# Transformer layer with causal attention, cross-attention, self-attention and routed expert feed-forward

A Trainium2 kernel in raw Bass, and a series of changes to it. Each change is traced through the code, then its result is given.

The kernel runs one transformer layer over 32 sequences of 56 tokens, handled as 16 tiles of 112 rows. After a projection stage and a causal recurrence over the 56 steps, three software pipelines `body_a`, `body_b` and `body_c` compute the first attention, cross-attention over a 1500-row context and a second self-attention, each with layer normalisation. A last stage weighs eight experts and accumulates them in `acc`. Each engine runs its own instruction stream inside one block, and all order between streams comes from counting semaphores raised when an instruction or load completes. The eight banks of the PSUM tensor `ps` are shared by the tensor, scalar and vector engines, so many of these semaphores exist to keep two engines out of one bank.

## The inputs

The reference program's inputs, by name, type and shape:

~~~text
x: float32 [32, 56, 128]
ctx_1024: float32 [32, 1500, 128]
L0_attn_Wq: float32 [128, 128]
L0_attn_Wk: float32 [128, 128]
L0_attn_Wv: float32 [128, 128]
L0_attn_Wo: float32 [128, 128]
L0_attn_Ww1: float32 [128, 8]
L0_attn_Ww2: float32 [8, 128]
L0_attn_Wb: float32 [128, 16]
L0_attn_Wf: float32 [128, 16]
L0_attn_delta: float32 [16]
L0_xattn_Wq: float32 [128, 128]
L0_xattn_bq: float32 [128]
L0_xattn_Wk: float32 [128, 128]
L0_xattn_bk: float32 [128]
L0_xattn_Wv: float32 [128, 128]
L0_xattn_bv: float32 [128]
L0_ffn_ln1_g: float32 [128]
L0_ffn_ln1_b: float32 [128]
L0_ffn_w_qkv: float32 [128, 384]
L0_ffn_b_qkv: float32 [384]
L0_ffn_w_o: float32 [128, 128]
L0_ffn_b_o: float32 [128]
L0_ffn_ln2_g: float32 [128]
L0_ffn_ln2_b: float32 [128]
L0_ffn_gate_w: float32 [128, 8]
L0_ffn_gate_b: float32 [8]
L0_ffn_W1: float32 [8, 128, 512]
L0_ffn_b1: float32 [8, 512]
L0_ffn_W2: float32 [8, 512, 128]
L0_ffn_b2: float32 [8, 128]
~~~

## The kernel

This version passes the check below. Parts that the changes do not touch are left out, as marked.

~~~python
from contextlib import ExitStack
import concourse.bass as bass
from concourse import mybir
F32 = mybir.dt.float32
ALU = mybir.AluOpType
ACT = mybir.ActivationFunctionType
AX = mybir.AxisListType
NB, NS, D, H = 32, 56, 128, 16
HD = D // H
NT = NB // 2
TP = 2 * NS
NTOK = NB * NS
CH = 4
CW = NTOK // CH
T8 = 8
NK = NS // T8
GB = NB // CH
HB = NB // 2
NCTX = 1500
NCC = 12
CR = NCTX // NCC
QP = 120
NE, FF = 8, 4 * D
FC = FF // 128
NEG = -1.0e30
EPS = 1e-05
SCALE_HD = float(HD) ** -0.5
SCALE_D = float(D) ** -0.5
def live(j, n):
    return not isinstance(j, int) or 0 <= j < n
def past(j, r):
    return not isinstance(j, int) or j >= r
def pipeline(eng, n, skew, lo, unroll, body):
    for i in range(lo):
        body(i, i % unroll)
    with eng.Fori(lo // unroll, n // unroll, 1) as r:
        for u in range(unroll):
            body(r * unroll + u, u)
    for i in range(n, n + skew):
        body(i, i % unroll)
def build(nc, a, out):
    ctx = ExitStack()
    with ctx:
        def sb(name, shape):
            return ctx.enter_context(nc.sbuf_tensor(name, shape, F32))
        def sem(name):
            return ctx.enter_context(nc.semaphore(name))
        ps = ctx.enter_context(nc.psum_tensor("ps", [128, 8, 512], F32))
# ... lines 49 to 69 left out
        BVR, BOR, GBR = rows_b[:, 0:D], rows_b[:, D:2 * D], rows_b[:, 2 * D:]
# ... lines 71 to 83 left out
            def __init__(self, name, size):
                self.t, self.size = sb(name, [128, size]), size
                self.at = 0
            def take(self, n):
                self.at += n
                assert self.at <= self.size, (self.at, self.size)
                return self.t[:, self.at - n:self.at]
            def restart(self, at=0):
                self.at = at
# ... lines 93 to 99 left out
        E = R2.take(NK * NB * NS).rearrange("p (k n) -> p k n", k=NK)
# ... lines 101 to 157 left out
        def tok(t):
            return t[:, :].rearrange("p (b n) -> p b n", n=NS)
        block = ctx.enter_context(nc.Block())
        @block.sync
        def _(sp):
            sp.dma_start(res[:, :, :], xflat).then_inc(s_x, 16)
            for t, n in ((wq, "Wq"), (wk, "Wk"), (ww1, "Ww1"), (ww2, "Ww2"), (wv, "Wv"), (wo, "Wo")):
                sp.dma_start(t[:, :], a["L0_attn_" + n]).then_inc(s_w1, 16)
            sp.dma_start(wbf[:, 0:H], a["L0_attn_Wb"]).then_inc(s_w1, 16)
            sp.dma_start(wbf[:, H:2 * H], a["L0_attn_Wf"]).then_inc(s_w1, 16)
            sp.dma_start(delta[:, :], a["L0_attn_delta"].rearrange("(h o) -> h o", o=1).broadcast_to([H, HD]).rearrange("h (d o) -> h d o", o=1)).then_inc(s_w1, 16)
            X, F = "L0_xattn_", "L0_ffn_"
            for t, n in ((xw[:, 0, :], X + "Wq"), (xw[:, 1, :], X + "Wv"), (xw[:, 2, :], X + "Wk"), (wqkv[:, :], F + "w_qkv"),
                         (w_o[:, :], F + "w_o"), (gate_w[:, :], F + "gate_w"), (b2_nat[:, :], F + "b2")):
                sp.dma_start(t, a[n]).then_inc(s_w2, 16)
            sp.dma_start(b1_nat[:, :], a[F + "b1"].rearrange("e (c f) -> (e c) f", f=128)).then_inc(s_w2, 16)
            bqkv = a[F + "b_qkv"].rearrange("(s d o) -> s d o", s=3, o=1)
            for t, v in ((BQ, a[X + "bq"]), (BK, a[X + "bk"]), (G1, a[F + "ln1_g"]), (B1, a[F + "ln1_b"]), (FQ, bqkv[0]),
                         (FK, bqkv[1]), (FV, bqkv[2]), (G2, a[F + "ln2_g"]), (B2, a[F + "ln2_b"])):
                sp.dma_start(t, v if len(v.shape) == 2 else v.rearrange("(d o) -> d o", o=1)).then_inc(s_w2, 16)
            for lo, v in ((0, a[X + "bv"]), (D, a[F + "b_o"]), (2 * D, a[F + "gate_b"])):
                sp.dma_start(rows[:, lo:lo + v.shape[0]], v.rearrange("(o d) -> o d", o=1)).then_inc(s_w2, 16)
            ctx_v = a["ctx_1024"].rearrange("(i two) (p c) d -> i p two (c d)", two=2, c=NCC)
            sp.wait_ge(s_S, 2 * NS)
            sp.wait_ge(s_K, 2 * (NS - 1))
            for i in range(4):
                sp.dma_start(ctxr[0:CR, i], ctx_v[i]).then_inc(b_ctx[i], 16)
            with sp.Fori(1, NT // 4, 1) as r:
                for u in range(4):
                    sp.wait_ge(b_pv, r * 4 + u - 3)
                    sp.wait_ge(s_S, 2 * NS)
                    sp.dma_start(ctxr[0:CR, u], ctx_v[r * 4 + u]).then_inc(b_ctx[u], 16)
            w1_v = a[F + "W1"]
            w2_v = a[F + "W2"].rearrange("e (c f) d -> e f c d", f=128)
            def expert(e, u):
                sp.dma_start(w1r[:, u, :], w1_v[e]).then_inc(m_w[u], 16)
                sp.dma_start(w2r[:, u], w2_v[e]).then_inc(m_w[u], 16)
            expert(0, 0)
            expert(1, 1)
            with sp.Fori(1, NE // 2, 1) as r:
                for u in range(2):
                    e = r * 2 + u
                    sp.wait_ge(m_w[u], 32)
                    sp.wait_ge(m_hid, (e - 1) * (CH * FC))
                    sp.wait_ge(m_out, (e - 1) * CH)
                    expert(e, u)
            oflat = out.rearrange("b n d -> (b n) d").rearrange("(i p) d -> p i d", p=TP)
            sp.wait_ge(f_y, NT)
            sp.dma_start(oflat, acc[:, :, :]).then_inc(s_out, 16)
            sp.wait_ge(s_out, 16)
        NW1 = 9 * 16
        NW2 = 20 * 16
        def stat(u, lo, n=1, rows=TP):
            return small[0:rows, u % 4, lo:lo + n]
        ST1, MV1, LN1, RS1, ST2, MV2, LN2, RS2 = 0, 6, 8, 9, 10, 16, 18, 19
        MX, QB, M2, NBI, DEN, RDN, HMX, HSM, HRI = 20, 21, 22, 23, 24, 25, 26, 42, 58
        @block.gpsimd
        def _(pool):
            links = [0]
            def link(ins):
                links[0] += 1
                ins.then_inc(s_link, 1)
                pool.wait_ge(s_link, links[0])
# ... lines 221 to 255 left out
            K, Q = tok(kT), tok(qT)
            pool.wait_ge(s_dve0, 4)
            for t in range(NS):
                W = T8 * (t // T8 + 1)
                for half in range(2):
# ... lines 261 to 263 left out
                    if t >= 2:
                        pool.wait_ge(s_S, 2 * (t - 2) + half + 1)
                    o = Tq[:, half, t % 2, 0:HB * W].rearrange("p (b j) -> p b j", j=W)
                    nc.gpsimd.tensor_tensor(o, K[:, bs, 0:W], Q[:, bs, t:t + 1].broadcast_to([128, HB, W]),
                                            ALU.mult).then_inc(s_Tq, 1)
            pool.wait_ge(s_S, 2 * NS)
            pool.wait_ge(s_K, 2 * (NS - 1))
            pool.memset(vpa, 0.0).then_inc(a_zero, 1)
            pool.wait_ge(a_zero, 1)
            pool.wait_ge(s_vev, 2)
            pool.wait_ge(s_rinv, NK)
            pool.wait_ge(s_prep_ev, 4)
            def body_a(i, u):
                if live(i, NT):
# ... lines 278 to 297 left out
            def body_b(i, u):
                if live(i, NT):
                    pool.wait_ge(b_qxe, CH)
                    if past(i, 2):
                        pool.wait_ge(b_qt, i - 1)
                    nc.gpsimd.tensor_copy(qxs[:, u % 2, :], qx[:, bass.ts(i, TP)]).then_inc(b_qxs, 1)
                j = i - 4
                if live(j, NT):
                    x2 = stage[0:TP, u % 4, 1, :]
                    pool.wait_ge(b_x2, j + 1)
                    nc.gpsimd.tensor_tensor(res[:, bass.ds(j, 1), :].rearrange("p i d -> p (i d)"), x2, BOR, ALU.add).then_inc(b_rb, 1)
                    nc.gpsimd.tensor_copy(x2n[:, bass.ds(j, 1), :].rearrange("p i d -> p (i d)"), x2).then_inc(b_rb, 1)
# ... lines 310 to 312 left out
            def body_c(i, u):
                if live(i, NT):
                    pool.wait_ge(b_hte, NT)
                    if past(i, 4):
                        pool.wait_ge(c_qkv, i - 3)
                    nc.gpsimd.tensor_copy(hs[:, u % 4, :, :].rearrange("p b (r n) -> p b r n", r=2),
                                          xT[:, bass.ts(i, TP)].rearrange("p (b n) -> p b n", b=2).unsqueeze(2)
                                          .broadcast_to([128, 2, 2, NS])).then_inc(c_hs, 1)
                j = i - 4
                if live(j, NT):
                    pool.wait_ge(c_y, j + 1)
                    pool.wait_ge(b_rb, 2 * NT)
                    nc.gpsimd.tensor_tensor(acc[:, bass.ds(j, 1), :].rearrange("p i d -> p (i d)"), stage[0:TP, u % 4, 0, :],
                                            x2n[:, bass.ds(j, 1), :].rearrange("p i d -> p (i d)"), ALU.add).then_inc(c_acc, 1)
                j = i - 1
                if live(j, NT):
                    pool.wait_ge(c_ri, j + 1)
                    p = pf[0:QP, (u - 1) % 2, :].rearrange("p (h j) -> p h j", h=H)
                    nc.gpsimd.tensor_tensor(p, p, stat(u - 1, HRI, H, QP).unsqueeze(2).broadcast_to([QP, H, NS]),
                                            ALU.mult).then_inc(c_nrm, 1)
                j = i - 5
                if live(j, NT):
                    pool.wait_ge(c_hte, j + 1)
                    nc.gpsimd.tensor_copy(xT[:, bass.ts(j, TP)], h2s[:, (u - 5) % 4, :]).then_inc(c_hx, 1)
            pipeline(pool, NT, 6, 8, 4, body_c)
        @block.scalar
        def _(act):
            def chunk(t, c):
                return t[:, c * CW:(c + 1) * CW]
# ... lines 342 to 357 left out
            for c in range(CH):
                act.wait_ge(s_pe0, 21 + c)
                nc.scalar.activation(chunk(bwT, c), ps[:, 4 + c, 0:CW], ACT.Exp, scale=-1.0).then_inc(s_ev0, 1)
            act.wait_ge(s_const, 1)
            for c in range(CH):
                act.wait_ge(s_pe0, 25 + c)
                nc.scalar.activation(chunk(tmpB, c), ps[:, c, 0:CW], ACT.Ln, bias=eps_ww[:, :]).then_inc(s_ev0, 1)
            act.wait_ge(s_ev0, 28)
            nc.scalar.activation(tmpB[:, :], tmpB[:, :], ACT.Exp, scale=-0.5).then_inc(s_act0, 1)
            act.wait_ge(s_dve0, 4)
            act.wait_ge(s_w1, NW1)
            for c in range(CH):
                act.wait_ge(s_pe0, 29 + c)
                nc.scalar.activation(chunk(fcT, c), ps[:, 4 + c, 0:CW], ACT.Identity, bias=delta[:, :]).then_inc(s_ev0, 1)
            act.wait_ge(s_ev0, 32)
            nc.scalar.activation(tmpA[:, :], fcT[:, :], ACT.Abs).then_inc(s_act0, 1)
            act.wait_ge(s_act0, 2)
            nc.scalar.activation(tmpA[:, :], tmpA[:, :], ACT.Exp, scale=-1.0).then_inc(s_act0, 1)
            act.wait_ge(s_act0, 3)
            nc.scalar.activation(tmpA[:, :], tmpA[:, :], ACT.Ln, bias=1.0).then_inc(s_act0, 1)
            for k in range(NK):
                W = T8 * (k + 1)
                act.wait_ge(s_sub, k + 1)
                e = E[:, k, :].rearrange("p (b j) -> p b j", j=NS)[:, :, 0:W]
                nc.scalar.activation(e, e, ACT.Exp).then_inc(s_exp, 1)
            def body_a(i, u):
                if live(i, NT):
                    act.wait_ge(a_tr, i + 1)
                    if past(i, 2):
                        act.wait_ge(a_pv, i - 1)
                    nc.scalar.copy(paT[0:TP, u % 2, :],
                                   ps[0:TP, 2 * (u % 2):2 * (u % 2) + 2, :].rearrange("p b n -> p (b n)")[:, 0:NK * 128])\
                        .then_inc(a_pt, 1)
                j = i - 2
                if live(j, NT):
                    act.wait_ge(a_mv, j + 1)
                    nc.scalar.activation(stat(u - 2, LN1), stat(u - 2, MV1 + 1), ACT.Ln, bias=eps_ln[0:TP, :]).then_inc(a_ln, 1)
                    act.wait_ge(a_ln, j + 1)
                    nc.scalar.activation(stat(u - 2, RS1), stat(u - 2, LN1), ACT.Exp, scale=-0.5).then_inc(a_rs, 1)
                j = i - 1
                if live(j, NT):
                    act.wait_ge(a_pv, j + 1)
                    if past(j, 2):
                        act.wait_ge(a_wo, j - 1)
                    nc.scalar.copy(oTa[:, (u - 1) % 2, :], ps[:, 4 + (u - 1) % 2, 0:TP]).then_inc(a_o, 1)
                j = i - 3
                if live(j, NT):
                    act.wait_ge(a_xt, j + 1)
                    nc.scalar.copy(xT[:, bass.ts(j, TP)], ps[:, 7, 0:TP]).then_inc(a_xe, 1)
            pipeline(act, NT, 3, 8, 4, body_a)
            for c in range(CH):
                act.wait_ge(b_qx, c + 1)
                nc.scalar.activation(chunk(qx, c), ps[:, c, 0:CW], ACT.Identity, bias=BQ).then_inc(b_qxe, 1)
            def body_b(i, u):
                if live(i, NT):
                    act.wait_ge(b_qt, i + 1)
                    if past(i, 2):
                        act.wait_ge(b_sc, i - 1)
                    nc.scalar.copy(qts[:, u % 2, :], ps[:, 7, 0:TP]).then_inc(b_qte, 1)
                for q in (0, 2, 4):
                    if live(i, NT):
                        act.wait_ge(b_ct, 6 * i + q + 1)
                        b, t = q // 3, q % 3
                        nc.scalar.copy(cT[:, u % 2, b * NCTX + t * 4 * CR:b * NCTX + (t + 1) * 4 * CR],
                                       ps[:, 3, 0:4 * CR]).then_inc(b_cta, 1)
                    j = i - 4
                    if q == 2 and live(j, NT):
                        act.wait_ge(b_ont, j + 1)
                        if past(j, 2):
                            act.wait_ge(b_wv, j - 1)
                        nc.scalar.copy(oxT[:, u % 2, :].rearrange("p (b n) -> p b n", b=2),
                                       ps[:, 7, 128:256].rearrange("p (b n) -> p b n", b=2)[:, :, 0:NS]).then_inc(b_one, 1)
                j = i - 1
                if live(j, NT):
                    act.wait_ge(b_nb, j + 1)
                    if past(j, 2):
                        act.wait_ge(b_ptr, 3 * (j - 1))
                    nc.scalar.activation(px[0:QP, (u - 1) % 2, :].rearrange("p (t n) -> p t n", t=3), ps[0:QP, 0:3, 0:4 * CR],
                                         ACT.Exp, bias=stat(u - 1, NBI, 1, QP), scale=SCALE_D,
                                         accum_out=stat(u - 1, DEN, 1, QP)).then_inc(b_exp, 1)
                j = i - 4
                if live(j, NT):
                    act.wait_ge(b_mv, j + 1)
                    nc.scalar.activation(stat(u - 4, LN1), stat(u - 4, MV1 + 1), ACT.Ln, bias=eps_ln[0:TP, :]).then_inc(b_ln, 1)
                    act.wait_ge(b_ln, j + 1)
                    nc.scalar.activation(stat(u - 4, RS1), stat(u - 4, LN1), ACT.Exp, scale=-0.5).then_inc(b_rs, 1)
                    act.wait_ge(b_mv2, j + 1)
                    nc.scalar.activation(stat(u - 4, LN2), stat(u - 4, MV2 + 1), ACT.Ln, bias=eps_ln[0:TP, :]).then_inc(b_ln2, 1)
                    act.wait_ge(b_ln2, j + 1)
                    nc.scalar.activation(stat(u - 4, RS2), stat(u - 4, LN2), ACT.Exp, scale=-0.5).then_inc(b_rs2, 1)
                j = i - 5
                if live(j, NT):
                    act.wait_ge(s_w2, NW2)
                    act.wait_ge(b_ht, j + 1)
                    nc.scalar.activation(xT[:, bass.ts(j, TP)], ps[:, 7, 384:384 + TP], ACT.Identity, bias=B1,
                                         scale=G1).then_inc(b_hte, 1)
            pipeline(act, NT, 5, 8, 4, body_b)
            def body_c(i, u):
                if live(i, NT):
                    act.wait_ge(c_qkv, i + 1)
                    if past(i, 2):
                        act.wait_ge(c_sc, i - 1)
                    nc.scalar.activation(qs[:, u % 2, :], ps[:, 0, 0:TP], ACT.Identity, bias=FQ).then_inc(c_q, 1)
                j = i - 4
                if live(j, NT):
                    act.wait_ge(c_mv, j + 1)
                    nc.scalar.activation(stat(u - 4, LN1), stat(u - 4, MV1 + 1), ACT.Ln, bias=eps_ln[0:TP, :]).then_inc(c_ln, 1)
                    act.wait_ge(c_ln, j + 1)
                    nc.scalar.activation(stat(u - 4, RS1), stat(u - 4, LN1), ACT.Exp, scale=-0.5).then_inc(c_rs, 1)
                j = i - 2
                if live(j, NT):
                    act.wait_ge(c_ptr, j + 1)
                    if past(j, 2):
                        act.wait_ge(c_pv, j - 1)
                    nc.scalar.copy(pfT[0:TP, u % 2, :].rearrange("p (k n) -> p k n", k=2), ps[0:TP, 5:7, 0:4 * QP]).then_inc(c_pte, 1)
                j = i - 1
                if live(j, NT):
                    act.wait_ge(c_sub, j + 1)
                    p = pf[0:QP, (u - 1) % 2, :]
                    nc.scalar.activation(p, p, ACT.Exp, scale=SCALE_HD).then_inc(c_exp, 1)
                j = i - 5
                if live(j, NT):
                    act.wait_ge(c_ht, j + 1)
                    if past(j, 4):
                        act.wait_ge(c_gt, j - 3)
                        act.wait_ge(c_hx, j - 3)
                    nc.scalar.activation(h2s[:, (u - 5) % 4, :], ps[:, 7, 256:256 + TP], ACT.Identity, bias=B2,
                                         scale=G2).then_inc(c_hte, 1)
                j = i - 3
                if live(j, NT):
                    act.wait_ge(c_pv, j + 1)
                    if past(j, 2):
                        act.wait_ge(c_wo, j - 1)
                    nc.scalar.activation(ofT[:, (u - 3) % 2, :], ps[:, 7, 0:TP], ACT.Identity, bias=FV).then_inc(c_o, 1)
            pipeline(act, NT, 6, 8, 4, body_c)
            act.wait_ge(m_link, 12)
            nc.scalar.activation(gs[:, 4, :], gs[:, 4, :], ACT.Exp).then_inc(m_e, 1)
            def relu(e, u):
                for c in range(CH):
                    n = e * CH + c
                    for f in range(FC):
                        act.wait_ge(s_prep_ev, 4)
                        if f == 0 and past(n, 2):
                            act.wait_ge(m_out, n - 1)
                        act.wait_ge(m_hid, n * FC + f + 1)
                        nc.scalar.activation(hid[:, c % 2, f, :], ps[:, f, 0:CW], ACT.Relu,
                                             bias=b1T[:, bass.ds(e * FC + f, 1)]).then_inc(m_relu, 1)
            pipeline(act, NE, 0, 2, 2, relu)
            act.wait_ge(f_mv, NT)
            nc.scalar.activation(gs[:, 1, :], gt[:, 1, :, 1], ACT.Ln, bias=eps_ln[0:TP, :]).then_inc(f_ln, 1)
            act.wait_ge(f_ln, 1)
            nc.scalar.activation(gs[:, 2, :], gs[:, 1, :], ACT.Exp, scale=-0.5).then_inc(f_rs, 1)
        @block.vector
        def _(dve):
# ... lines 512 to 533 left out
            for j in range(2):
                dve.wait_ge(s_v, j + 1)
                dve.tensor_copy(v_nat[:, 8 * j:8 * j + 8, :].rearrange("p (c i) d -> p c (i d)", c=2),
                                ps[0:TP, 2 * j:2 * j + 2, :]).then_inc(s_vev, 1)
            dve.wait_ge(s_prep, 1)
            dve.tensor_copy(xwqT[:, :], ps[:, 4, 0:D]).then_inc(s_prep_ev, 1)
            dve.tensor_copy(xwvT[:, :], ps[:, 4, D:2 * D]).then_inc(s_prep_ev, 1)
            dve.tensor_copy(b1T[:, :], ps[:, 4, 2 * D:2 * D + NE * FC]).then_inc(s_prep_ev, 1)
            dve.tensor_copy(rows_b[:, :], ps[0:TP, 5, 0:2 * D + NE]).then_inc(s_prep_ev, 1)
            dve.wait_ge(s_fct, 1)
            dve.tensor_copy(fct8[:, :, :], ps[:, 7, 0:NB * NK].rearrange("p (b k) -> p b k", k=NK)).then_inc(s_fct8, 1)
            def step_T(t, half):
                bs = slice(half * HB, (half + 1) * HB)
                if t >= 2:
                    dve.wait_ge(s_K, 2 * (t - 2) + half + 1)
                dve.tensor_tensor(Tw[:, half, 0:HB * t].rearrange("p (b j) -> p b j", j=t), K[:, bs, 0:t],
                                  Wv[:, bs, t:t + 1].broadcast_to([128, HB, t]), ALU.mult).then_inc(s_T, 1)
            def softmax_logits(k):
                W = T8 * (k + 1)
                e = E[:, k, :].rearrange("p (b j) -> p b j", j=NS)
                if k == 0:
                    dve.wait_ge(s_const, 3)
                    dve.wait_ge(s_fct8, 1)
                dve.wait_ge(s_S, 2 * T8 * (k + 1))
                dve.tensor_tensor(e[:, :, 0:W].rearrange("p (c b) j -> p c b j", c=CH),
                                  ps[:, 4:8, 0:GB * W].rearrange("p c (b j) -> p c b j", j=W),
# ... lines 560 to 569 left out
            def softmax_sum(k):
                W = T8 * (k + 1)
                e = E[:, k, :].rearrange("p (b j) -> p b j", j=NS)
                dve.wait_ge(s_exp, k + 1)
                dve.tensor_reduce(rowsum[:, k, :], e[:, :, 0:W], AX.X, ALU.add).then_inc(s_sum, 1)
                dve.wait_ge(s_sum, k + 1)
                dve.reciprocal(rinv[:, k, :], rowsum[:, k, :]).then_inc(s_rinv, 1)
# ... lines 577 to 598 left out
            softmax_sum(NK - 1)
            def body_a(i, u):
                j = i - 2
                if live(j, NT):
                    y, x1 = stage[0:TP, (u - 2) % 4, 0, :], stage[0:TP, (u - 2) % 4, 1, :]
                    dve.wait_ge(a_wo, j + 1)
                    dve.tensor_tensor(y, ps[0:TP, 6, 0:D], res[:, bass.ds(j, 1), :].rearrange("p i d -> p (i d)"), ALU.add).then_inc(a_y, 1)
                    dve.wait_ge(a_y, j + 1)
                    dve.bn_stats(stat(u - 2, ST1, 6), y).then_inc(a_st, 1)
                    dve.wait_ge(s_vev, 2)
                    dve.wait_ge(a_st, j + 1)
                    dve.bn_aggr(stat(u - 2, MV1, 2), stat(u - 2, ST1, 6)).then_inc(a_mv, 1)
                    dve.wait_ge(a_rs, j + 1)
                    if past(j, 4):
                        dve.wait_ge(a_rb, j - 3)
                    dve.tensor_scalar(x1, y, stat(u - 2, MV1), stat(u - 2, RS1), ALU.subtract, ALU.mult).then_inc(a_x1, 1)
            pipeline(dve, NT, 3, 8, 4, body_a)
            def body_b(i, u):
                if live(i, NT):
                    dve.wait_ge(b_qte, i + 1)
                    dve.tensor_copy(stat(u, QB, 1, QP), ps[0:QP, 7, TP:TP + 1]).then_inc(b_qb, 1)
                    for q in (1, 3, 5):
                        dve.wait_ge(b_ct, 6 * i + q + 1)
                        if q == 1 and past(i, 2):
                            dve.wait_ge(b_sc, i - 1)
                        b, t = q // 3, q % 3
                        dve.tensor_copy(cT[:, u % 2, b * NCTX + t * 4 * CR:b * NCTX + (t + 1) * 4 * CR],
                                        ps[:, 4, 0:4 * CR]).then_inc(b_ctd, 1)
                j = i - 1
# ... lines 628 to 635 left out
                                      ALU.subtract, ALU.mult).then_inc(b_nb, 1)
                y, x2, h = (stage[0:TP, u % 4, k, :] for k in range(3))
                for r in range(3):
                    j = i - 4
                    if r == 0 and live(j, NT):
                        dve.wait_ge(b_wv, j + 1)
                        dve.tensor_tensor(y, ps[0:TP, 7, 256:384], res[:, bass.ds(j, 1), :].rearrange("p i d -> p (i d)"), ALU.add).then_inc(b_y, 1)
                        dve.wait_ge(b_y, j + 1)
                        dve.bn_stats(stat(u, ST1, 6), y).then_inc(b_st, 1)
                        dve.wait_ge(s_vev, 2)
                        dve.wait_ge(b_st, j + 1)
                        dve.bn_aggr(stat(u, MV1, 2), stat(u, ST1, 6)).then_inc(b_mv, 1)
                    if r == 1 and live(j, NT):
                        dve.wait_ge(b_rs, j + 1)
                        if past(j, 4):
                            dve.wait_ge(b_rb, 2 * (j - 3))
                        dve.tensor_scalar(x2, y, stat(u, MV1), stat(u, RS1), ALU.subtract, ALU.mult).then_inc(b_x2, 1)
                        dve.wait_ge(b_x2, j + 1)
                        dve.bn_stats(stat(u, ST2, 6), x2).then_inc(b_st2, 1)
                        dve.wait_ge(s_vev, 2)
                        dve.wait_ge(b_st2, j + 1)
                        dve.bn_aggr(stat(u, MV2, 2), stat(u, ST2, 6)).then_inc(b_mv2, 1)
                    if r == 2 and live(j, NT):
                        dve.wait_ge(b_rs2, j + 1)
                        if past(j, 4):
                            dve.wait_ge(b_ht, j - 3)
                        dve.tensor_scalar(h, x2, stat(u, MV2), stat(u, RS2), ALU.subtract, ALU.mult).then_inc(b_h, 1)
                    j = i - 2
                    if live(j, NT):
                        dve.wait_ge(b_ptr, 3 * j + r + 1)
                        if r == 0 and past(j, 2):
                            dve.wait_ge(b_pv, j - 1)
                        dve.tensor_copy(pxT[0:CR, u % 2, r * 4 * QP:(r + 1) * 4 * QP], ps[0:CR, 5, 0:4 * QP]).then_inc(b_pte, 1)
# ... lines 669 to 674 left out
                    if past(j, 2):
                        dve.wait_ge(b_ont, j - 1)
                    dve.tensor_scalar(onx[:, (u - 3) % 2, :], ps[0:QP, 6, 0:D], stat(u - 3, RDN, 1, QP), None,
                                      ALU.mult).then_inc(b_on, 1)
            pipeline(dve, NT, 5, 8, 4, body_b)
            dve.wait_ge(c_zero, 1)
            dve.wait_ge(b_rb, 2 * NT)
            def body_c(i, u):
                if live(i, NT):
                    dve.wait_ge(c_q, i + 1)
                    if past(i, 2):
                        dve.wait_ge(c_sc, i - 1)
                    dve.scalar_tensor_tensor(km[:, u % 2, :, :], ps[:, 0, TP:2 * TP].unsqueeze(1).broadcast_to([128, 4, TP]), FK,
                                             quad_mask[:, :].unsqueeze(2).broadcast_to([128, 4, TP]), ALU.add, ALU.mult)\
                        .then_inc(c_km, 1)
                    if past(i, 4):
                        dve.wait_ge(c_pv, i - 3)
                    dve.tensor_tensor(vpf[0:TP, u % 4, :, :].rearrange("p b (k c) -> p b k c", c=48)[:, :, :, 0:2 * HD],
                                      ps[0:TP, 0, 2 * TP:2 * TP + 2 * D].rearrange("p (b k c) -> p b k c", b=2, c=2 * HD),
                                      half_mask[:, :].unsqueeze(1).unsqueeze(1).broadcast_to([TP, 2, 8, 2 * HD]),
                                      ALU.mult).then_inc(c_vp, 1)
                j = i - 4
                y, h = stage[0:TP, u % 4, 0, :], stage[0:TP, u % 4, 2, :]
                if live(j, NT):
                    dve.wait_ge(c_wo, j + 1)
                    if past(j, 4):
                        dve.wait_ge(c_acc, j - 3)
                    dve.tensor_tensor(y, ps[0:TP, 7, 128:256], res[:, bass.ds(j, 1), :].rearrange("p i d -> p (i d)"), ALU.add).then_inc(c_y, 1)
                    dve.wait_ge(c_y, j + 1)
                    dve.bn_stats(stat(u, ST1, 6), y).then_inc(c_st, 1)
                    dve.wait_ge(s_vev, 2)
                    dve.wait_ge(c_st, j + 1)
                    dve.bn_aggr(stat(u, MV1, 2), stat(u, ST1, 6)).then_inc(c_mv, 1)
                j = i - 1
                p = pf[0:QP, (u - 1) % 2, :]
                if live(j, NT):
                    sc = ps[0:QP, 1:5, 0:4 * NS].rearrange("p g (h j) -> p g h j", j=NS)
                    dve.wait_ge(c_sc, j + 1)
                    dve.tensor_reduce(stat(u - 1, HMX, H, QP).rearrange("p (g h) -> p g h", g=4), sc, AX.X, ALU.max).then_inc(c_mx, 1)
                    dve.wait_ge(c_mx, j + 1)
                    if past(j, 2):
                        dve.wait_ge(c_ptr, j - 1)
                    dve.tensor_tensor(p.rearrange("p (g h j) -> p g h j", g=4, j=NS), sc,
                                      stat(u - 1, HMX, H, QP).rearrange("p (g h) -> p g h", g=4).unsqueeze(3)
                                      .broadcast_to([QP, 4, 4, NS]), ALU.subtract).then_inc(c_sub, 1)
                j = i - 4
                if live(j, NT):
                    dve.wait_ge(c_rs, j + 1)
                    if past(j, 4):
                        dve.wait_ge(c_ht, j - 3)
                    dve.tensor_scalar(h, y, stat(u, MV1), stat(u, RS1), ALU.subtract, ALU.mult).then_inc(c_h, 1)
                j = i - 1
                if live(j, NT):
                    dve.wait_ge(c_exp, j + 1)
                    dve.tensor_reduce(stat(u - 1, HSM, H, QP), p.rearrange("p (h j) -> p h j", j=NS), AX.X, ALU.add).then_inc(c_sum, 1)
                    dve.wait_ge(c_sum, j + 1)
                    dve.reciprocal(stat(u - 1, HRI, H, QP), stat(u - 1, HSM, H, QP)).then_inc(c_ri, 1)
                j = i - 6
                if live(j, NT):
                    dve.wait_ge(c_gt, j + 1)
                    dve.tensor_tensor(lg[:, bass.ds(j, 1), :].rearrange("p i d -> p (i d)"), ps[0:TP, 7, 384:384 + NE], GBR, ALU.add).then_inc(c_lg, 1)
            pipeline(dve, NT, 6, 8, 4, body_c)
            links = [0]
            def link(ins):
                links[0] += 1
                ins.then_inc(m_link, 1)
                dve.wait_ge(m_link, links[0])
            dve.wait_ge(c_lg, NT)
            def wide(x):
                return x.unsqueeze(2).broadcast_to([TP, NT, NE])
            iota_w = iota8[:, :].unsqueeze(1).broadcast_to([TP, NT, NE])
            eq, val, one1, l2, one2 = (gt[:, k, :, :] for k in range(5))
            def largest(logits, top, one):
                link(dve.tensor_reduce(top, logits, AX.X, ALU.max))
                link(dve.tensor_tensor(eq, logits, wide(top), ALU.is_equal))
                link(dve.scalar_tensor_tensor(val, eq, -float(NE), iota_w, ALU.mult, ALU.add))
                link(dve.tensor_reduce(gs[:, 5, :], val, AX.X, ALU.min))
                link(dve.tensor_tensor(one, val, wide(gs[:, 5, :]), ALU.is_equal))
# ... lines 753 to 773 left out
            def weigh(e, u):
                for c in range(CH):
                    n = e * CH + c
                    dve.wait_ge(m_out, n + 1)
                    if past(n, CH):
                        dve.wait_ge(m_acc, 4 * (n - 3))
                    for k in range(4):
                        t = acc[:, 4 * c + k, :]
                        dve.scalar_tensor_tensor(t, ps[0:TP, 4 + c % 2, k * D:(k + 1) * D],
                                                 ew[:, 4 * c + k, bass.ds(e, 1)], t, ALU.mult, ALU.add).then_inc(m_acc, 1)
# ... lines 784 to 799 left out
        def _(pe):
# ... lines 801 to 806 left out
            def project(first, w, src, bank, need):
                for c in range(CH):
                    pe.wait_ge(s_ev0, need + c)
                    pe.matmul(ps[0:w.shape[1], bank + c, 0:CW], w, src[0:w.shape[0], c * CW:(c + 1) * CW],
                              start=True, stop=True).then_inc(s_pe0, 1)
# ... lines 812 to 828 left out
            pe.wait_ge(s_ev0, 32)
            pe.wait_ge(s_w2, NW2)
            pe.transpose(ps[:, 4, 0:D], xw[:, 0, :], ident[:, :])
            pe.transpose(ps[:, 4, D:2 * D], xw[:, 1, :], ident[:, :])
            pe.transpose(ps[:, 4, 2 * D:2 * D + NE * FC], b1_nat[:, :], ident[0:NE * FC, 0:NE * FC])
            pe.matmul(ps[0:TP, 5, 0:2 * D + NE], ones_row[:, :], rows[:, :], start=True, stop=True).then_inc(s_prep, 1)
            F = fcT[:, :].rearrange("p (b k t) -> p b k t", k=NK, t=T8)
# ... lines 836 to 839 left out
            pe.wait_ge(s_fct8, 1)
            pe.wait_ge(s_prep_ev, 4)
            pe.wait_ge(s_vev, 2)
            def reduce_U(t, half):
                pe.wait_ge(s_T, 2 * (t - 1) + half + 1)
                for c in range(2):
                    mm = pe.matmul(ps[:, 2 * half + c, 0:GB * t], blockones[:, :],
                                   Tw[:, half, c * GB * t:(c + 1) * GB * t], start=True, stop=True)
                mm.then_inc(s_U, 1)
            def reduce_S(t, half):
# ... lines 850 to 857 left out
                for c in range(2):
                    mm = pe.matmul(ps[:, 4 + 2 * half + c, 0:GB * W], head_win[:, (7 - t % T8) * H:(15 - t % T8) * H],
                                   Tq[:, half, t % 2, c * GB * W:(c + 1) * GB * W],
                                   start=False, stop=(t % T8 == T8 - 1))
                mm.then_inc(s_S, 1)
            for t in range(NS):
                for half in range(2):
# ... lines 865 to 910 left out
            def body_b(i, u):
                v = u % 2
                if live(i, NT):
                    pe.wait_ge(b_qxs, i + 1)
                    if not isinstance(i, int) or i >= 6:
                        pe.wait_ge(b_hte, i - 5)
                    pe.matmul(ps[:, 7, 0:TP], xw[:, 2, :], qxs[:, v, :], start=True, stop=True)
                    for b in range(2):
                        mm = pe.matmul(ps[64 * b:64 * b + NS, 7, TP:TP + 1], qxs[:, v, b * NS:(b + 1) * NS], BK,
                                       start=True, stop=True)
                    mm.then_inc(b_qt, 1)
                for q in range(6):
                    b, t = q // 3, q % 3
# ... lines 924 to 935 left out
                    if live(j, NT):
                        if q == 0:
                            pe.wait_ge(b_cta, 3 * (j + 1))
                            pe.wait_ge(b_ctd, 3 * (j + 1))
                            pe.wait_ge(b_qte, j + 1)
                            if past(j, 1):
                                pe.wait_ge(b_exp, j)
                        w = (u - 1) % 2
                        mm = pe.matmul(ps[64 * b:64 * b + NS, t, 0:4 * CR], qts[:, w, b * NS:(b + 1) * NS],
                                       cT[:, w, b * NCTX + t * 4 * CR:b * NCTX + (t + 1) * 4 * CR], start=True, stop=True)
                        if q == 5:
                            mm.then_inc(b_sc, 1)
                    j = i - 4
                    if q == 2 and live(j, NT):
                        pe.wait_ge(b_on, j + 1)
                        if live(i, NT):
                            pe.wait_ge(b_qte, i + 1)
                            pe.wait_ge(b_qb, i + 1)
                        else:
                            pe.wait_ge(b_hte, i - 5)
                        pe.transpose(ps[:, 7, 128:128 + QP], onx[:, v, :], ident[0:QP, 0:QP]).then_inc(b_ont, 1)
                for r in range(3):
                    j = i - 2
                    if live(j, NT):
                        pe.wait_ge(b_exp, j + 1)
                        if r > 0 or past(j, 1):
                            pe.wait_ge(b_pte, 3 * j + r)
                        for k in range(4):
# ... lines 964 to 981 left out
                    j = i - 4
                    if r == 0 and live(j, NT):
                        pe.wait_ge(b_one, j + 1)
                        pe.matmul(ps[0:TP, 7, 256:384], oxT[:, v, :], xwvT[:, :], start=True, stop=True).then_inc(b_wv, 1)
                    j = i - 5
                    if r == 1 and live(j, NT):
                        pe.wait_ge(b_h, j + 1)
                        if live(i - 4, NT):
                            pe.wait_ge(b_y, i - 3)
                        elif past(j, 1):
                            pe.wait_ge(b_hte, j)
                        pe.transpose(ps[:, 7, 384:384 + TP], stage[0:TP, (u - 5) % 4, 2, :], ident[0:TP, 0:TP]).then_inc(b_ht, 1)
            pipeline(pe, NT, 5, 8, 4, body_b)
            def body_c(i, u):
                v = u % 2
                if live(i, NT):
                    pe.wait_ge(c_hs, i + 1)
                    if past(i, 1):
                        pe.wait_ge(c_q, i)
                        pe.wait_ge(c_km, i)
                        pe.wait_ge(c_vp, i)
# ... lines 1003 to 1005 left out
                    for b in range(2):
                        mm = pe.matmul(ps[0:TP, 0, 2 * TP + b * D:2 * TP + (b + 1) * D], hs[:, u % 4, b, :], wqkv[:, 2 * D:3 * D],
                                       start=True, stop=True)
                    mm.then_inc(c_qkv, 1)
                j = i - 4
                if live(j, NT):
# ... lines 1012 to 1014 left out
                if live(j, NT):
                    w = (u - 1) % 2
                    pe.wait_ge(c_q, j + 1)
                    pe.wait_ge(c_km, j + 1)
                    if past(j, 1):
# ... lines 1020 to 1085 left out
            def second(n, c, w):
                pe.wait_ge(m_relu, FC * n)
                if past(n, 3):
                    pe.wait_ge(m_acc, 4 * (n - 2))
                for k in range(4):
                    for f in range(FC):
                        mm = pe.matmul(ps[0:TP, 4 + c % 2, k * D:(k + 1) * D], hid[:, c % 2, f, k * TP:(k + 1) * TP],
                                       w2r[:, w, f, :], start=(f == 0), stop=(f == FC - 1))
                mm.then_inc(m_out, 1)
            def experts(e, u):
                for c in range(CH):
                    n = e * CH + c
                    if c == 0:
                        pe.wait_ge(m_w[u], 16 * (e - u) + 32)
                    for f in range(FC):
                        if past(n, 1):
                            pe.wait_ge(m_relu, FC * (n - 1) + f + 1)
                        pe.matmul(ps[:, f, 0:CW], w1r[:, u, f * 128:(f + 1) * 128], xT[:, c * CW:(c + 1) * CW],
                                  start=True, stop=True).then_inc(m_hid, 1)
                    if past(n, 1):
                        second(n, (c - 1) % CH, u if c else 1 - u)
            pipeline(pe, NE, 0, 2, 2, experts)
            second(NE * CH, CH - 1, 1)
_INS = ["x", "ctx_1024"] + ["L0_attn_" + n for n in ("Wq", "Wk", "Wv", "Wo", "Ww1", "Ww2", "Wb", "Wf", "delta")] + \
# ... lines 1110 to 1112 left out
def kernel(**inputs):
# ... lines 1114 to 1119 left out
    for name in _INS:
        v = _np.ascontiguousarray(inputs[name])
        arrays["in_" + name] = v
        args[name] = nc.dram_tensor("in_" + name, v.shape, _mybir.dt.from_np(v.dtype), kind="ExternalInput").ap()
    o = nc.dram_tensor("out_0", (NB, NS, D), _mybir.dt.float32, kind="ExternalOutput").ap()
# ... lines 1125 to 1128 left out
~~~

## The check

Each version is built for the chip and then run in the instruction-level simulator with its race detector on. The run must end, and the outputs must be finite and agree with the reference within bounds. A version can fail by a data race (a PSUM bank conflict among them), a semaphore race, a deadlock, NaN or inf, wrong values, a read of memory that it has not written, or a refusal by the build. The simulator fills memory that was never written with NaN and refuses most reads of bytes that still belong to an earlier tile.

## Change 1, to the kernel above

~~~diff
--- before.py
+++ after.py
@@ -197,9 +197,9 @@
             with sp.Fori(1, NE // 2, 1) as r:
                 for u in range(2):
                     e = r * 2 + u
-                    sp.wait_ge(m_w[u], 32)
                     sp.wait_ge(m_hid, (e - 1) * (CH * FC))
                     sp.wait_ge(m_out, (e - 1) * CH)
+                    sp.wait_ge(m_w[u], 32)
                     expert(e, u)
             oflat = out.rearrange("b n d -> (b n) d").rearrange("(i p) d -> p i d", p=TP)
             sp.wait_ge(f_y, NT)
@@ -447,7 +447,6 @@
                     nc.scalar.activation(stat(u - 4, RS2), stat(u - 4, LN2), ACT.Exp, scale=-0.5).then_inc(b_rs2, 1)
                 j = i - 5
                 if live(j, NT):
-                    act.wait_ge(s_w2, NW2)
                     act.wait_ge(b_ht, j + 1)
                     nc.scalar.activation(xT[:, bass.ts(j, TP)], ps[:, 7, 384:384 + TP], ACT.Identity, bias=B1,
                                          scale=G1).then_inc(b_hte, 1)
@@ -495,10 +494,9 @@
             def relu(e, u):
                 for c in range(CH):
                     n = e * CH + c
+                    if past(n, 2):
+                        act.wait_ge(m_out, n - 1)
                     for f in range(FC):
-                        act.wait_ge(s_prep_ev, 4)
-                        if f == 0 and past(n, 2):
-                            act.wait_ge(m_out, n - 1)
                         act.wait_ge(m_hid, n * FC + f + 1)
                         nc.scalar.activation(hid[:, c % 2, f, :], ps[:, f, 0:CW], ACT.Relu,
                                              bias=b1T[:, bass.ds(e * FC + f, 1)]).then_inc(m_relu, 1)
@@ -605,7 +603,6 @@
                     dve.tensor_tensor(y, ps[0:TP, 6, 0:D], res[:, bass.ds(j, 1), :].rearrange("p i d -> p (i d)"), ALU.add).then_inc(a_y, 1)
                     dve.wait_ge(a_y, j + 1)
                     dve.bn_stats(stat(u - 2, ST1, 6), y).then_inc(a_st, 1)
-                    dve.wait_ge(s_vev, 2)
                     dve.wait_ge(a_st, j + 1)
                     dve.bn_aggr(stat(u - 2, MV1, 2), stat(u - 2, ST1, 6)).then_inc(a_mv, 1)
                     dve.wait_ge(a_rs, j + 1)
@@ -642,8 +639,8 @@
                         dve.tensor_tensor(y, ps[0:TP, 7, 256:384], res[:, bass.ds(j, 1), :].rearrange("p i d -> p (i d)"), ALU.add).then_inc(b_y, 1)
                         dve.wait_ge(b_y, j + 1)
                         dve.bn_stats(stat(u, ST1, 6), y).then_inc(b_st, 1)
+                        dve.wait_ge(b_st, j + 1)
                         dve.wait_ge(s_vev, 2)
-                        dve.wait_ge(b_st, j + 1)
                         dve.bn_aggr(stat(u, MV1, 2), stat(u, ST1, 6)).then_inc(b_mv, 1)
                     if r == 1 and live(j, NT):
                         dve.wait_ge(b_rs, j + 1)
@@ -652,8 +649,8 @@
                         dve.tensor_scalar(x2, y, stat(u, MV1), stat(u, RS1), ALU.subtract, ALU.mult).then_inc(b_x2, 1)
                         dve.wait_ge(b_x2, j + 1)
                         dve.bn_stats(stat(u, ST2, 6), x2).then_inc(b_st2, 1)
+                        dve.wait_ge(b_st2, j + 1)
                         dve.wait_ge(s_vev, 2)
-                        dve.wait_ge(b_st2, j + 1)
                         dve.bn_aggr(stat(u, MV2, 2), stat(u, ST2, 6)).then_inc(b_mv2, 1)
                     if r == 2 and live(j, NT):
                         dve.wait_ge(b_rs2, j + 1)
~~~

The change reorders several waits, hoists the `m_out` wait in `relu` out of its inner loop, and drops the act waits on `s_w2` and `s_prep_ev` and the `s_vev` wait in the vector `body_a`. Two things are to be checked: whether `B1` and `G1` have landed before act reads them in `body_b`, and whether `b1T` is fully written before `relu` reads it.

`B1` and `G1` are two of the twenty loads that sync issues with `.then_inc(s_w2, 16)`. `NW2` is 20 * 16 = 320, so a wait at that value passes only when all twenty have landed. The tensor engine executes `pe.wait_ge(s_w2, NW2)` before its `s_prep` transposes, and its `body_b` stands later in the same stream. The Trainium skill's TensorE page states that matmuls start and complete in program order. The `b_ht` transpose therefore completes after that wait, and act still executes `act.wait_ge(b_ht, j + 1)` before reading both columns. They have landed.

`b1T` is written by the third of four vector copies that each add 1 to `s_prep_ev`. The tensor engine executes `pe.wait_ge(s_prep_ev, 4)` ahead of `experts`, whose first-layer matmuls raise `m_hid`. `relu` keeps `act.wait_ge(m_hid, n * FC + f + 1)`, so each read of `b1T` follows all four copies. The hoisted `m_out` wait was taken only at `f == 0` and still precedes the first write of `hid`. The dropped `s_vev` wait counts the vector engine's copies into `v_nat`, which `bn_aggr` does not read.

Verdict: it passes the check.

Result: the version passed the check.

## Change 2, on top of change 1

~~~diff
--- before.py
+++ after.py
@@ -447,6 +447,7 @@
                     nc.scalar.activation(stat(u - 4, RS2), stat(u - 4, LN2), ACT.Exp, scale=-0.5).then_inc(b_rs2, 1)
                 j = i - 5
                 if live(j, NT):
+                    act.wait_ge(s_w2, NW2)
                     act.wait_ge(b_ht, j + 1)
                     nc.scalar.activation(xT[:, bass.ts(j, TP)], ps[:, 7, 384:384 + TP], ACT.Identity, bias=B1,
                                          scale=G1).then_inc(b_hte, 1)
@@ -497,6 +498,7 @@
                     if past(n, 2):
                         act.wait_ge(m_out, n - 1)
                     for f in range(FC):
+                        act.wait_ge(s_prep_ev, 4)
                         act.wait_ge(m_hid, n * FC + f + 1)
                         nc.scalar.activation(hid[:, c % 2, f, :], ps[:, f, 0:CW], ACT.Relu,
                                              bias=b1T[:, bass.ds(e * FC + f, 1)]).then_inc(m_relu, 1)
@@ -603,6 +605,7 @@
                     dve.tensor_tensor(y, ps[0:TP, 6, 0:D], res[:, bass.ds(j, 1), :].rearrange("p i d -> p (i d)"), ALU.add).then_inc(a_y, 1)
                     dve.wait_ge(a_y, j + 1)
                     dve.bn_stats(stat(u - 2, ST1, 6), y).then_inc(a_st, 1)
+                    dve.wait_ge(s_vev, 2)
                     dve.wait_ge(a_st, j + 1)
                     dve.bn_aggr(stat(u - 2, MV1, 2), stat(u - 2, ST1, 6)).then_inc(a_mv, 1)
                     dve.wait_ge(a_rs, j + 1)
@@ -985,8 +988,6 @@
                         pe.wait_ge(b_h, j + 1)
                         if live(i - 4, NT):
                             pe.wait_ge(b_y, i - 3)
-                        elif past(j, 1):
-                            pe.wait_ge(b_hte, j)
                         pe.transpose(ps[:, 7, 384:384 + TP], stage[0:TP, (u - 5) % 4, 2, :], ident[0:TP, 0:TP]).then_inc(b_ht, 1)
             pipeline(pe, NT, 5, 8, 4, body_b)
             def body_c(i, u):
~~~

The change restores three waits on `s_w2`, `s_prep_ev` and `s_vev`, and removes the tensor engine's `b_hte` wait before the `b_ht` transpose in `body_b`. Two things are to be checked: whether `b_y` orders each non-final transpose after act's read of the preceding tile, and whether act has finished reading `ps[:, 7, 384:384 + TP]` before the final transpose overwrites it.

For trips 5 to 19 `live(i - 4, NT)` is true, and the tensor engine waits `pe.wait_ge(b_y, i - 3)` before transposing tile i - 5. The vector engine raises that count after `b_wv` at i - 3, whose matmul waited for `b_one` at i - 3. Act raises `b_one` at `q == 2` of its trip i, behind its trip i - 1, which, for i of 6 or more, ended with the read of tile i - 6. Act's queue is strict FIFO, so each of these transposes follows the read of the preceding tile.

The final transpose is tile 15 in trip 20, where i - 4 is 16 and the `b_y` branch is skipped. Its remaining wait is `b_h` at 16. The vector engine raises that after `b_rs2` at 16, which act raises in trip 19 from the `RS2` step. Act's very next instruction in that trip reads tile 14 from `ps[:, 7, 384:384 + TP]`. The tensor engine last waited for `b_hte` at 14, which covers the tiles up to 13 and not tile 14. The transpose can overwrite tile 14 in bank 7 during act's read, which is a data race.

Verdict: it fails with a data race.

Result: the version failed with a data race.

~~~text
PsumBankConflict: PSUM bank conflict (core 0): PE WRITE(ps) and the earlier Activation READ(ps) both use PSUM bank 7, partitions 0-31, and nothing orders them: the earlier instruction is Activation instruction #306 and engine PE is only synchronized with Activation instructions through #305. Two engines may not access one 2048-byte PSUM bank within the same 32-partition quadrant at the same time, reads included and whether or not their bytes overlap (here partitions 0-127 on Activation and 0-127 on PE): the bank is one single-ported RAM per partition and the hardware does not arbitrate. On trn2 the NEFF runs to completion and NRT reports TRAINIUM_NC_ERROR_TYPE_PSUM_COLLISION (NRT_EXEC_COMPLETED_WITH_ERR, code 1004), a colliding read can return corrupted data and a colliding Activation or DVE write is mostly dropped; measured for every pairing of a PE write, an Activation read or write and a DVE read or write in one block, clean across quadrants and across banks. Order the two with a semaphore wait, or put them on different banks. (neuron-cc's scheduler fences such pairs, in a pass concourse does not run; Tile serializes the accesses to each PSUM bank.)
[cut]
~~~

## Change 3, on top of change 1

~~~diff
--- before.py
+++ after.py
@@ -185,7 +185,6 @@
             with sp.Fori(1, NT // 4, 1) as r:
                 for u in range(4):
                     sp.wait_ge(b_pv, r * 4 + u - 3)
-                    sp.wait_ge(s_S, 2 * NS)
                     sp.dma_start(ctxr[0:CR, u], ctx_v[r * 4 + u]).then_inc(b_ctx[u], 16)
             w1_v = a[F + "W1"]
             w2_v = a[F + "W2"].rearrange("e (c f) d -> e f c d", f=128)
@@ -199,7 +198,6 @@
                     e = r * 2 + u
                     sp.wait_ge(m_hid, (e - 1) * (CH * FC))
                     sp.wait_ge(m_out, (e - 1) * CH)
-                    sp.wait_ge(m_w[u], 32)
                     expert(e, u)
             oflat = out.rearrange("b n d -> (b n) d").rearrange("(i p) d -> p i d", p=TP)
             sp.wait_ge(f_y, NT)
@@ -447,6 +445,7 @@
                     nc.scalar.activation(stat(u - 4, RS2), stat(u - 4, LN2), ACT.Exp, scale=-0.5).then_inc(b_rs2, 1)
                 j = i - 5
                 if live(j, NT):
+                    act.wait_ge(s_w2, NW2)
                     act.wait_ge(b_ht, j + 1)
                     nc.scalar.activation(xT[:, bass.ts(j, TP)], ps[:, 7, 384:384 + TP], ACT.Identity, bias=B1,
                                          scale=G1).then_inc(b_hte, 1)
@@ -497,6 +496,7 @@
                     if past(n, 2):
                         act.wait_ge(m_out, n - 1)
                     for f in range(FC):
+                        act.wait_ge(s_prep_ev, 4)
                         act.wait_ge(m_hid, n * FC + f + 1)
                         nc.scalar.activation(hid[:, c % 2, f, :], ps[:, f, 0:CW], ACT.Relu,
                                              bias=b1T[:, bass.ds(e * FC + f, 1)]).then_inc(m_relu, 1)
@@ -603,6 +603,7 @@
                     dve.tensor_tensor(y, ps[0:TP, 6, 0:D], res[:, bass.ds(j, 1), :].rearrange("p i d -> p (i d)"), ALU.add).then_inc(a_y, 1)
                     dve.wait_ge(a_y, j + 1)
                     dve.bn_stats(stat(u - 2, ST1, 6), y).then_inc(a_st, 1)
+                    dve.wait_ge(s_vev, 2)
                     dve.wait_ge(a_st, j + 1)
                     dve.bn_aggr(stat(u - 2, MV1, 2), stat(u - 2, ST1, 6)).then_inc(a_mv, 1)
                     dve.wait_ge(a_rs, j + 1)
~~~

The change restores three compute-engine waits and removes two waits from the sync engine's loops, on `s_S` before `ctxr` loads and on `m_w[u]` before `expert`. Two things are to be checked: whether the remaining waits order each `ctxr` load after every `s_S` increment, and whether `m_hid` and `m_out` order both earlier increments of `m_w[u]` before `expert(e, u)` issues new ones.

`reduce_S` ends in `mm.then_inc(s_S, 1)`, one count per step and half, so 56 steps and two halves make `2 * NS` = 112. Sync executes `sp.wait_ge(s_S, 2 * NS)` before the first four `ctxr` loads, and the loop stands behind that wait in the same stream. A semaphore that only counts up stays at 112, so every later load also follows the last increment. Slot reuse is still held by `sp.wait_ge(b_pv, r * 4 + u - 3)`.

`expert(e, u)` adds 32 to `m_w[u]`, last used by expert e - 2. The tensor engine starts that expert only after `pe.wait_ge(m_w[u], 16 * (e - u) + 32)`, evaluated at e - 2: 32 for the first user of a slot, 64 for the second, which is everything issued so far. Its 16 first-layer matmuls bring `m_hid` to (e - 1) * 16, and its last chunk brings `m_out` to (e - 1) * 4. Sync waits for exactly these counts. Both earlier loads have therefore landed, and the reads of `w1r` and `w2r` are finished, before new increments start.

Verdict: it passes the check.

Result: the version passed the check.
